# Moving a fourteenth table from gathers to the one-hot lookup, with re-paired tables, three gather groups per tile and a new step order

A Trainium2 kernel in raw Bass, reviewed for correctness before it was run.

## The reference

~~~python
import numpy as np
import jax
import jax.numpy as jnp
def _softmax(x, axis=-1):
    return jax.nn.softmax(x, axis=axis)
def _gelu(x):
    return jax.nn.gelu(x, approximate=True)
def _silu(x):
    return jax.nn.silu(x)
def _sigmoid(x):
    return jax.nn.sigmoid(x)
def _layernorm(x, axis=-1, eps=1e-05):
    m = jnp.mean(x, axis=axis, keepdims=True)
    v = jnp.var(x, axis=axis, keepdims=True)
    return (x - m) / jnp.sqrt(v + eps)
def _scatter_add(tgt, idx, src, axis=0):
    return tgt.at[idx].add(src)
def _segment_sum(src, seg, n):
    return jax.ops.segment_sum(src, seg, n)
kernel_name = 'mk_dlrm_tower_d1_rec_r8_766735'
def setup_inputs(seed: int=0):
    np.random.seed(seed)
    _w = jnp.asarray
    def _rec_inputs():
        import jax
        import jax.numpy as jnp
        _tk = jax.random.key(seed)
        ids = jnp.stack([jax.random.randint(jax.random.fold_in(_tk, 200 + f), (512,), 0, v, jnp.int32) for f, v in enumerate([12500, 125000, 1250, 12500, 1000, 1000, 1000, 12500, 12500, 1250, 12500, 1250, 1000, 1250, 1250, 1250, 1000, 12500, 1250, 12500, 12500, 1250, 1250, 1000, 1250, 1250])], axis=1)
        tbl_0 = 0.05 * jax.random.normal(jax.random.fold_in(_tk, 500 + 0), (12500, 128), jnp.float32)
        tbl_1 = 0.05 * jax.random.normal(jax.random.fold_in(_tk, 500 + 1), (125000, 128), jnp.float32)
        tbl_2 = 0.05 * jax.random.normal(jax.random.fold_in(_tk, 500 + 2), (1250, 128), jnp.float32)
        tbl_3 = 0.05 * jax.random.normal(jax.random.fold_in(_tk, 500 + 3), (12500, 128), jnp.float32)
        tbl_4 = 0.05 * jax.random.normal(jax.random.fold_in(_tk, 500 + 4), (1000, 128), jnp.float32)
        tbl_5 = 0.05 * jax.random.normal(jax.random.fold_in(_tk, 500 + 5), (1000, 128), jnp.float32)
        tbl_6 = 0.05 * jax.random.normal(jax.random.fold_in(_tk, 500 + 6), (1000, 128), jnp.float32)
        tbl_7 = 0.05 * jax.random.normal(jax.random.fold_in(_tk, 500 + 7), (12500, 128), jnp.float32)
        tbl_8 = 0.05 * jax.random.normal(jax.random.fold_in(_tk, 500 + 8), (12500, 128), jnp.float32)
        tbl_9 = 0.05 * jax.random.normal(jax.random.fold_in(_tk, 500 + 9), (1250, 128), jnp.float32)
        tbl_10 = 0.05 * jax.random.normal(jax.random.fold_in(_tk, 500 + 10), (12500, 128), jnp.float32)
        tbl_11 = 0.05 * jax.random.normal(jax.random.fold_in(_tk, 500 + 11), (1250, 128), jnp.float32)
        tbl_12 = 0.05 * jax.random.normal(jax.random.fold_in(_tk, 500 + 12), (1000, 128), jnp.float32)
        tbl_13 = 0.05 * jax.random.normal(jax.random.fold_in(_tk, 500 + 13), (1250, 128), jnp.float32)
        tbl_14 = 0.05 * jax.random.normal(jax.random.fold_in(_tk, 500 + 14), (1250, 128), jnp.float32)
        tbl_15 = 0.05 * jax.random.normal(jax.random.fold_in(_tk, 500 + 15), (1250, 128), jnp.float32)
        tbl_16 = 0.05 * jax.random.normal(jax.random.fold_in(_tk, 500 + 16), (1000, 128), jnp.float32)
        tbl_17 = 0.05 * jax.random.normal(jax.random.fold_in(_tk, 500 + 17), (12500, 128), jnp.float32)
        tbl_18 = 0.05 * jax.random.normal(jax.random.fold_in(_tk, 500 + 18), (1250, 128), jnp.float32)
        tbl_19 = 0.05 * jax.random.normal(jax.random.fold_in(_tk, 500 + 19), (12500, 128), jnp.float32)
        tbl_20 = 0.05 * jax.random.normal(jax.random.fold_in(_tk, 500 + 20), (12500, 128), jnp.float32)
        tbl_21 = 0.05 * jax.random.normal(jax.random.fold_in(_tk, 500 + 21), (1250, 128), jnp.float32)
        tbl_22 = 0.05 * jax.random.normal(jax.random.fold_in(_tk, 500 + 22), (1250, 128), jnp.float32)
        tbl_23 = 0.05 * jax.random.normal(jax.random.fold_in(_tk, 500 + 23), (1000, 128), jnp.float32)
        tbl_24 = 0.05 * jax.random.normal(jax.random.fold_in(_tk, 500 + 24), (1250, 128), jnp.float32)
        tbl_25 = 0.05 * jax.random.normal(jax.random.fold_in(_tk, 500 + 25), (1250, 128), jnp.float32)
        _rk = jax.random.fold_in(_tk, 7)
        r_dense = -0.000520686 + 1.00062 * jax.random.normal(jax.random.fold_in(_rk, 101), (512, 128), jnp.float32)
        W_top1 = 0.0456912 * jax.random.normal(jax.random.fold_in(_tk, 801), (479, 512), jnp.float32)
        W_top2 = 0.0441942 * jax.random.normal(jax.random.fold_in(_tk, 802), (512, 256), jnp.float32)
        W_top3 = 0.0625 * jax.random.normal(jax.random.fold_in(_tk, 803), (256, 1), jnp.float32)
        b_top1 = jnp.zeros((512,), jnp.float32)
        b_top2 = jnp.zeros((256,), jnp.float32)
        return (r_dense, ids, tbl_0, tbl_1, tbl_2, tbl_3, tbl_4, tbl_5, tbl_6, tbl_7, tbl_8, tbl_9, tbl_10, tbl_11, tbl_12, tbl_13, tbl_14, tbl_15, tbl_16, tbl_17, tbl_18, tbl_19, tbl_20, tbl_21, tbl_22, tbl_23, tbl_24, tbl_25, W_top1, b_top1, W_top2, b_top2, W_top3)
    r_dense, ids, tbl_0, tbl_1, tbl_2, tbl_3, tbl_4, tbl_5, tbl_6, tbl_7, tbl_8, tbl_9, tbl_10, tbl_11, tbl_12, tbl_13, tbl_14, tbl_15, tbl_16, tbl_17, tbl_18, tbl_19, tbl_20, tbl_21, tbl_22, tbl_23, tbl_24, tbl_25, W_top1, b_top1, W_top2, b_top2, W_top3 = _rec_inputs()
    def _L0_rec_setup():
        import jax, jax.numpy as jnp
        import numpy as np
        B, NUM_EMBS, D = (2048, 26, 128)
        key = jax.random.key(seed)
        k1, k2 = jax.random.split(key)
        dense = jax.random.normal(k1, (B, D), dtype=jnp.float32)
        embs = jax.random.normal(k2, (B, NUM_EMBS, D), dtype=jnp.float32)
        return {'dense': dense, 'embs': embs}
    _L0_rec_all = _L0_rec_setup()
    _L0_rec_in = {k: v for k, v in _L0_rec_all.items() if k in ()}
    del _L0_rec_all
    return {'r_dense': r_dense, 'ids': ids, 'tbl_0': tbl_0, 'tbl_1': tbl_1, 'tbl_2': tbl_2, 'tbl_3': tbl_3, 'tbl_4': tbl_4, 'tbl_5': tbl_5, 'tbl_6': tbl_6, 'tbl_7': tbl_7, 'tbl_8': tbl_8, 'tbl_9': tbl_9, 'tbl_10': tbl_10, 'tbl_11': tbl_11, 'tbl_12': tbl_12, 'tbl_13': tbl_13, 'tbl_14': tbl_14, 'tbl_15': tbl_15, 'tbl_16': tbl_16, 'tbl_17': tbl_17, 'tbl_18': tbl_18, 'tbl_19': tbl_19, 'tbl_20': tbl_20, 'tbl_21': tbl_21, 'tbl_22': tbl_22, 'tbl_23': tbl_23, 'tbl_24': tbl_24, 'tbl_25': tbl_25, 'W_top1': W_top1, 'b_top1': b_top1, 'W_top2': W_top2, 'b_top2': b_top2, 'W_top3': W_top3}
def reference(r_dense, ids, tbl_0, tbl_1, tbl_2, tbl_3, tbl_4, tbl_5, tbl_6, tbl_7, tbl_8, tbl_9, tbl_10, tbl_11, tbl_12, tbl_13, tbl_14, tbl_15, tbl_16, tbl_17, tbl_18, tbl_19, tbl_20, tbl_21, tbl_22, tbl_23, tbl_24, tbl_25, W_top1, b_top1, W_top2, b_top2, W_top3):
    import jax
    import jax.numpy as jnp
    def _L0_rec_ref(dense, embs):
        import jax, jax.numpy as jnp
        import numpy as np
        B, NUM_EMBS, D = (2048, 26, 128)
        T = jnp.concatenate([dense[:, None, :], embs], axis=1)
        N = T.shape[1]
        Z = jnp.einsum('bnd,bmd->bnm', T, T)
        iu0, iu1 = jnp.triu_indices(N, k=1)
        return Z[:, iu0, iu1]
    e = jnp.stack([tbl_0[ids[:, 0]], tbl_1[ids[:, 1]], tbl_2[ids[:, 2]], tbl_3[ids[:, 3]], tbl_4[ids[:, 4]], tbl_5[ids[:, 5]], tbl_6[ids[:, 6]], tbl_7[ids[:, 7]], tbl_8[ids[:, 8]], tbl_9[ids[:, 9]], tbl_10[ids[:, 10]], tbl_11[ids[:, 11]], tbl_12[ids[:, 12]], tbl_13[ids[:, 13]], tbl_14[ids[:, 14]], tbl_15[ids[:, 15]], tbl_16[ids[:, 16]], tbl_17[ids[:, 17]], tbl_18[ids[:, 18]], tbl_19[ids[:, 19]], tbl_20[ids[:, 20]], tbl_21[ids[:, 21]], tbl_22[ids[:, 22]], tbl_23[ids[:, 23]], tbl_24[ids[:, 24]], tbl_25[ids[:, 25]]], axis=1)
    z = _L0_rec_ref(r_dense, e)
    z = z.reshape(z.shape[0], -1)
    h = jnp.concatenate([z, r_dense], axis=1)
    h = jnp.maximum(h @ W_top1 + b_top1, 0.0)
    h = jnp.maximum(h @ W_top2 + b_top2, 0.0)
    y = h @ W_top3
    return y
_drawn_inputs = setup_inputs
def setup_inputs(seed=0):
    import zlib
    import numpy as np
    out = dict(_drawn_inputs(seed))
    spreads = {'b_top1': (0.0, 0.1), 'b_top2': (0.0, 0.1)}
    factors = {}
    for name, (base, spread) in spreads.items():
        noise = np.random.default_rng([zlib.crc32(name.encode()), seed]).standard_normal(out[name].shape)
        drawn = base * np.exp(spread * noise) if base else spread * noise
        out[name] = jnp.asarray(drawn.astype(out[name].dtype))
    for name, factor in factors.items():
        out[name] = (out[name] * factor).astype(out[name].dtype)
    return out
~~~

## The kernel before

This version passed the check below.

~~~python
from contextlib import ExitStack
import concourse.bass as bass
from concourse import mybir
P = 128
BATCH = 512
TILES = BATCH // P
D = 128
SIZES = [12500, 125000, 1250, 12500, 1000, 1000, 1000, 12500, 12500, 1250, 12500, 1250, 1000, 1250, 1250, 1250, 1000,
         12500, 1250, 12500, 12500, 1250, 1250, 1000, 1250, 1250]
FIELDS = len(SIZES)
PLACES = FIELDS + 1
PAD = 32
SAMPLES = 4
H1 = 512
H2 = 256
ONEHOT = [4, 5, 6, 12, 16, 2, 9, 11, 13, 14, 15, 18, 21]
K_OH = len(ONEHOT)
OH_ROWS = P
OH_CHUNKS = [-(-SIZES[f] // OH_ROWS) for f in ONEHOT]
KINDS = sorted(set(OH_CHUNKS))
MOST = max(OH_CHUNKS)
TABLES = 5
VECTOR_ROWS = [(2, 1), (2, 3), (3, 1), (3, 3)]
IDS = 6
HEADED = 2
HEAD = 3
PARTS = 3
HOTS = 8
SINGLES = 3
GROUP = 4
CHUNKS_PER_ROW = 3
CHUNKS_BEHIND = 14
GATHER_AFTER = {41: ("gram", 4)}
ACT_EVERY = 5
ACT_TABLES = [4, 6, 7, 8, 9, 10, 11, 12]
DENSE_AFTER = 5
COPIED_AFTER = 8
ROWS_AFTER = {4: [(0, 0)], 5: [(0, 1)], 6: [(0, 2)], 7: [(0, 3)], 8: [(1, 0)], 9: [(1, 1)], 10: [(1, 2)], 11: [(1, 3)]}
GATHERED = [f for f in range(FIELDS) if f not in ONEHOT]
PLACE_FIELDS = ONEHOT + GATHERED
FIRST = 1 + K_OH
ROW_TILES = TILES
LOOKUP_BANKS = 6
GROUPS = [(a, min(4, PLACES - a)) for a in range(FIRST, PLACES, 4)]
CHUNKS = 3
QUADS = P // PAD
LOW = FIELDS - QUADS * CHUNKS
SMALL = LOW - QUADS * CHUNKS
HIGH_ROWS = [LOW + CHUNKS * (g + 1) for g in range(QUADS)]
LOW_ROWS = [LOW - CHUNKS * g for g in range(QUADS)]
LOW_AT = [PAD - n for n in LOW_ROWS]
SMALL_AT = [PAD * (QUADS - SMALL + n) + HIGH_ROWS[QUADS - SMALL + n] for n in range(SMALL)]
MOVES = QUADS + SMALL
SCALAR_MOVES = 2
SHARED_MOVES = 3
PIECES = H2 // P
BLOCKS = H1 // P
BIAS_AT = PAD + HIGH_ROWS[1]
HALVES = 2
COUPLE = 2
COUPLED = PAD + FIELDS
GRAM_BANKS = 4
BANK = 512
QH = P // SAMPLES // HALVES
ACT_SAMPLES = 2
WARM_UP = 19
LOW_PARTS = {(i, 5 if i < SINGLES else 4 if OH_CHUNKS[i] == 8 else 6): (i + 1, 0, OH_CHUNKS[i + 1])
             for i in range(1, K_OH - 1)}
LOW_PARTS.update({(0, 0): (0, 0, HEAD), (0, 4): (0, HEAD, OH_CHUNKS[0]), (0, 5): (1, 0, HEAD),
                  (1, 1): (1, HEAD, OH_CHUNKS[1])})
def timeline():
    steps = []
    for i in range(K_OH):
        steps.append(("onehot", 0, i))
        steps += [("rows", t, g) for t, g in ROWS_AFTER.get(i, [])]
    steps += [("burst", 0, 0), ("gram", 0, 0), ("rows", 2, 0), ("rows", 2, 1), ("burst", 0, 1), ("gram", 0, 1),
              ("rows", 2, 2), ("dense", 0, 0), ("burst", 1, 0), ("gram", 1, 0), ("rows", 2, 3), ("burst", 1, 1),
              ("gram", 1, 1), ("layer1", 0, 0), ("layer1", 0, 1), ("rows", 3, 0), ("layer2", 0, 0), ("dense", 1, 0),
              ("layer1", 1, 0), ("layer1", 1, 1), ("rows", 3, 1), ("layer2", 1, 0), ("burst", 2, 0), ("gram", 2, 0),
              ("rows", 3, 2), ("burst", 2, 1), ("gram", 2, 1), ("rows", 3, 3), ("dense", 2, 0), ("burst", 3, 0),
              ("gram", 3, 0), ("burst", 3, 1), ("gram", 3, 1), ("layer1", 2, 0), ("layer1", 2, 1), ("dense", 3, 0),
              ("layer2", 2, 0), ("layer1", 3, 0), ("layer2", 3, 0), ("turn", 0, 0), ("layer3", 3, 0)]
    return steps
STEPS = timeline()
def banks_filled(step):
    return sum(kind == "rows" for kind, _, _ in STEPS[:STEPS.index(step) + 1])
def rows_copied(n, vector):
    made = [(t, g) for kind, t, g in STEPS if kind == "rows"][:n]
    return sum((step in VECTOR_ROWS) == vector for step in made)
def first_hot(i):
    return sum(OH_CHUNKS[:i])
def ends_group(k):
    return k % GROUP == GROUP - 1 or k + 1 in [first_hot(i + 1) for i in range(K_OH)]
def groups_used(n):
    return sum(ends_group(k) for k in range(n - 1)) + 1
def chunks_first(j):
    return min(j * CHUNKS_PER_ROW - CHUNKS_BEHIND, first_hot(K_OH))
def split_parts(i, c):
    return i + min(i, HEADED) + (1 if i >= HEADED or c < HEAD else 2)
def by_both(t, u):
    return t == TILES - 1 and u % 2 == 1
def units_ready(t, u):
    if by_both(t, u):
        return u // 2 + 1
    return t + 1 + (u // 2 if t == TILES - 1 else 0)
def pair_of(i):
    return i if i < SINGLES else i - (i - SINGLES) % 2
def field_of(i, c):
    return i if i < SINGLES else pair_of(i) + c % 2
def row_chunk(i, c):
    return c if i < SINGLES else (i - pair_of(i)) * OH_CHUNKS[i] // 2 + c // 2
def looked_up(f):
    return first_hot(f + 1 if f < SINGLES else pair_of(f) + 2)
def ids_slot(f):
    return f if f < SINGLES else (f - SINGLES + IDS - 2) % IDS
def ids_free(f):
    return max(SINGLES - 1, f - IDS + 2)
TABLE_OF = [i for i in range(K_OH) for _ in range(OH_CHUNKS[i])]
HOT_FIRST = [k for k, i in enumerate(TABLE_OF) if i < SINGLES or (k - first_hot(i)) % 2 == 0]
def hot_width(m):
    return 1 if TABLE_OF[HOT_FIRST[m]] < SINGLES else 2
def by_scalar(m):
    i = TABLE_OF[HOT_FIRST[m]]
    if i < SINGLES:
        return m % ACT_EVERY == ACT_EVERY - 1
    return i in ACT_TABLES and HOT_FIRST[m] + 2 == first_hot(i + 1)
def hots_made(m, scalar):
    return sum(by_scalar(x) == scalar for x in range(m + 1))
def dlrm_tower(nc, dense, ids, ids_oh, tbls, small, w1, w2, tail, ends, out):
    f32, f32r, i32 = mybir.dt.float32, mybir.dt.float32r, mybir.dt.int32
    ALU, ACT = mybir.AluOpType, mybir.ActivationFunctionType
    with ExitStack() as ctx:
        def sb(name, shape, dt=f32):
            return ctx.enter_context(nc.sbuf_tensor(name, shape, dt))
        def pb(name, shape):
            return ctx.enter_context(nc.psum_tensor(name, shape, f32))
        def sem(name):
            return ctx.enter_context(nc.semaphore(name))
        idx = sb("idx", [P, TILES, len(GATHERED)], i32)
        dense_t = sb("dense_t", [D, BATCH])
        rows = sb("rows", [P, ROW_TILES, len(GATHERED), D])
        XT = sb("XT", [P, BATCH, PAD])
        Zt = sb("Zt", [P, TILES, CHUNKS, P])
        w1_sb = sb("w1_sb", [P, CHUNKS + 1, H1])
        w2_sb = sb("w2_sb", [P, BLOCKS, H2])
        tail_sb = sb("tail_sb", [P, 2, PIECES])
        ident = sb("ident", [P, P])
        ends_sb = sb("ends_sb", [P, 2, H2])
        y_column = sb("y_column", [P, TILES - 1])
        y = sb("y", [1, P])
        y_rows = sb("y_rows", [TILES - 1, P])
        ids_bc = sb("ids_bc", [OH_ROWS, IDS, BATCH], i32)
        rownum_i = sb("rownum_i", [OH_ROWS, len(KINDS), MOST], i32)
        rownum = sb("rownum", [OH_ROWS, len(KINDS), MOST])
        minus_row = sb("minus_row", [OH_ROWS, len(KINDS), MOST])
        table = sb("table", [OH_ROWS, TABLES, MOST * D])
        t_hi = sb("t_hi", [OH_ROWS, PARTS, MOST * D], f32r)
        t_lo = sb("t_lo", [OH_ROWS, PARTS, MOST * D], f32r)
        hot = sb("hot", [OH_ROWS, HOTS, BATCH], f32r)
        apart = sb("apart", [OH_ROWS, 2, 2 * BATCH])
        Zlow = table.rearrange("p t w -> p (t w)")[0:LOW, 0:2 * LOW * P].rearrange("p (t n b) -> p t n b", t=2, n=LOW)
        past_low = table.rearrange("p t w -> p (t w)")[:, 2 * LOW * P:2 * LOW * P + 2 * H2]
        h2 = past_low[:, 0:H2].rearrange("p (v b) -> p v b", v=PIECES)
        h2_sum_sb = past_low[:, H2:2 * H2]
        h1 = apart[:, :, 0:H1].rearrange("p t (u b) -> p t u b", b=P)
        tp = pb("tp", [P, 2, BATCH])
        work = pb("work", [P, LOOKUP_BANKS, BANK])
        gr = work[:, 0:GRAM_BANKS, :].rearrange("p (h k) (q n) -> p h (k q) n", h=HALVES, n=COUPLE * PAD)
        l2 = work[:, GRAM_BANKS, :]
        l1 = work[:, GRAM_BANKS + 1, :].rearrange("p (u b) -> p u b", b=P)
        idx_in, dense_in, w1_in, w2_in = sem("idx_in"), sem("dense_in"), sem("w1_in"), sem("w2_in")
        ids_in = [sem(f"ids_in{i}") for i in range(K_OH)]
        tail_in = [sem(f"tail_in{i}") for i in range(HEADED)]
        table_in = [sem(f"table_in{i}") for i in range(K_OH)]
        rows_in = [[sem(f"rows_in{t}_{g}") for g in range(len(GROUPS))] for t in range(TILES)]
        low_in = [sem(f"low_in{t}") for t in range(TILES)]
        tail_in_last, ends_in = sem("tail_in_last"), sem("ends_in")
        low_in_pool, y_out = sem("low_in_pool"), sem("y_out")
        ident_zero, ident_ready, xt_ready, zt_ready = (
            sem("ident_zero"), sem("ident_ready"), sem("xt_ready"), sem("zt_ready"))
        iota_ready, rownum_ready = sem("iota_ready"), sem("rownum_ready")
        hi_ready, lo_ready, apart_ready = sem("hi_ready"), sem("lo_ready"), sem("apart_ready")
        hot_dve, hot_act, hot_used = sem("hot_dve"), sem("hot_act"), sem("hot_used")
        lookup_copied, last_copied, dense_copied = sem("lookup_copied"), sem("last_copied"), sem("dense_copied")
        lookup_dve = sem("lookup_dve")
        tp_full, tp_act, tp_dve = sem("tp_full"), sem("tp_act"), sem("tp_dve")
        gram_full, gram_dve, gram_act = sem("gram_full"), sem("gram_dve"), sem("gram_act")
        burst_done = sem("burst_done")
        low_dve, low_act = sem("low_dve"), sem("low_act")
        l1_part, l1_full, h1_ready, l2_full = sem("l1_part"), sem("l1_full"), sem("h1_ready"), sem("l2_full")
        h1_act, h2_act = sem("h1_act"), sem("h2_act")
        h2_sum, h2_ready, l3_full, y_ready = sem("h2_sum"), sem("h2_ready"), sem("l3_full"), sem("y_ready")
        turn_full, rows_ready, last_ready = sem("turn_full"), sem("rows_ready"), sem("last_ready")
        def lookup_bank(i):
            return work[:, (i - K_OH) % LOOKUP_BANKS, :]
        def l1_block(t, u):
            if t < TILES - 1:
                return l1[:, u, :]
            if u < COUPLE:
                return tp[:, u, 0:P]
            return work[:, u - COUPLE, 0:P]
        def l2_block(t, v):
            if t < TILES - 1:
                return l2[:, 0:H2] if t < TILES - 2 else work[:, GRAM_BANKS + 1, 0:H2]
            return work[:, GRAM_BANKS - 1 - v, 0:P]
        l3 = tp[0:1, 0, P:2 * P]
        y_turned = tp[0:TILES - 1, 1, P:2 * P]
        block = ctx.enter_context(nc.Block())
        def low_stars(queue, t, quadrants, moved):
            queue.wait_ge(low_dve, HALVES * (t + 1))
            queue.wait_ge(low_act, HALVES * (t + 1))
            queue.wait_ge(zt_ready, 1)
            for g in quadrants:
                n = LOW_ROWS[g]
                queue.dma_start(Zt[PAD * g + LOW_AT[g]:PAD * (g + 1), t, :, :].rearrange("n c b -> n (c b)"),
                                Zlow[0:n, t % 2, n - CHUNKS:n, :].rearrange("n c b -> n (c b)")).then_inc(moved, 16)
        @block.sync
        def _(sp):
            def table_ids(i):
                n = 1 if i < SINGLES else 2
                if i >= SINGLES + 2:
                    sp.wait_ge(hot_used, groups_used(first_hot(ids_free(i))))
                sp.dma_start(ids_bc[:, ids_slot(i):ids_slot(i) + n, :],
                             ids_oh[i:i + n, :, :].rearrange("f p b -> p f b")).then_inc(ids_in[i], 16)
            sp.dma_start(idx[:], ids.rearrange("p (t f) -> p t f", t=TILES)).then_inc(idx_in, 16)
            table_ids(0)
            for i in range(K_OH):
                n = OH_CHUNKS[i]
                if i >= TABLES:
                    sp.wait_ge(lo_ready, split_parts(i - TABLES, MOST))
                for part, (c0, c1) in enumerate([(0, HEAD), (HEAD, n)] if i < HEADED else [(0, n)]):
                    if i == 0 and part == 0:
                        continue
                    sp.dma_start(table[:, i % TABLES, c0 * D:c1 * D],
                                 small[i][:, c0 * D:c1 * D]).then_inc(table_in[i] if part == 0 else tail_in[i], 16)
                if i > 0 and pair_of(i) == i:
                    table_ids(i)
                if i == DENSE_AFTER:
                    sp.dma_start(dense_t[:], dense).then_inc(dense_in, 16)
            sp.dma_start(w1_sb[:], w1).then_inc(w1_in, 16)
            sp.dma_start(w2_sb[:], w2.rearrange("(j p) k -> p j k", p=P)).then_inc(w2_in, 16)
            sp.dma_start(tail_sb[:], tail).then_inc(tail_in_last, 16)
            sp.dma_start(ends_sb[:], ends.broadcast_to((P, 2 * H2)).rearrange("p (e k) -> p e k", e=2)).then_inc(ends_in, 16)
            for t in range(TILES):
                low_stars(sp, t, range(QUADS - (SHARED_MOVES if t == TILES - 1 else SCALAR_MOVES)), low_in[t])
                for n, at in enumerate(SMALL_AT):
                    sp.dma_start(Zt[at:at + 1, t, n:SMALL, :],
                                 Zlow[n:n + 1, t % 2, n:SMALL, :]).then_inc(low_in[t], 16)
            sp.wait_ge(rows_ready, 1)
            sp.dma_start(out[0:(TILES - 1) * P, :].rearrange("(t p) o -> t (p o)", t=TILES - 1), y_rows[:]).then_inc(y_out, 16)
            sp.wait_ge(last_ready, 1)
            sp.dma_start(out[(TILES - 1) * P:BATCH, :].rearrange("p o -> o p"), y[:]).then_inc(y_out, 16)
            sp.wait_ge(y_out, 16 * 2)
        @block.gpsimd
        def _(pool):
            nc.gpsimd.memset(ident[:], 0.0).then_inc(ident_zero, 1)
            for v, n in enumerate(KINDS):
                nc.gpsimd.iota(rownum_i[:, v, :], pattern=[[1, MOST]], base=0,
                               channel_multiplier=n).then_inc(iota_ready, 1)
            pool.wait_ge(ident_zero, 1)
            nc.gpsimd.affine_select(out=ident[:], in_=ident[:], compare_op=ALU.not_equal, fill=1.0, base=0,
                                    pattern=[[-1, P]], channel_multiplier=1).then_inc(ident_ready, 1)
            nc.gpsimd.memset(Zt[:], 1.0).then_inc(zt_ready, 1)
            def row_turn(j):
                if 0 < chunks_first(j) and chunks_first(j - 1) < first_hot(K_OH):
                    pool.wait_ge(hot_used, groups_used(chunks_first(j)))
                if j in GATHER_AFTER:
                    kind, n = GATHER_AFTER[j]
                    if kind == "burst":
                        pool.wait_ge(burst_done, n)
                    else:
                        pool.wait_ge(gram_full, n)
            pool.wait_ge(idx_in, 16)
            for t in range(TILES):
                for g, (a, n) in enumerate(GROUPS):
                    for place in range(a, a + n):
                        f = PLACE_FIELDS[place - 1]
                        row_turn(t * len(GATHERED) + place - FIRST)
                        nc.gpsimd.indirect_dma_start(
                            rows[:, t, place - FIRST, :], None, tbls[f],
                            bass.IndirectOffsetOnAxis(ap=idx[:, t, place - FIRST:place - FIRST + 1], axis=0)).then_inc(rows_in[t][g], 16)
            low_stars(nc.gpsimd, TILES - 1, range(QUADS - SHARED_MOVES, QUADS), low_in_pool)
        @block.tensor
        def _(pe):
            banks, halves = 0, 0
            def from_dense(t, u):
                nc.tensor.matmul(l1_block(t, u), w1_sb[:, CHUNKS, u * P:(u + 1) * P], dense_t[:, t * P:(t + 1) * P],
                                 start=t == TILES - 1 or u == 0, stop=False)
            def from_pairs(t, u):
                for c in range(CHUNKS):
                    last = nc.tensor.matmul(l1_block(t, u), w1_sb[:, c, u * P:(u + 1) * P],
                                            Zt[:, t, c, :], start=False,
                                            stop=c == CHUNKS - 1 and (t == TILES - 1 or u == BLOCKS - 1))
                return last
            def couples(t, i, half, first, end):
                for q in range(first, end):
                    for s in range(0, SAMPLES, COUPLE):
                        b = t * P + (i * SAMPLES + s) * QH + COUPLE * q
                        last = nc.tensor.matmul(gr[PAD * s:PAD * s + COUPLED, half, q, 0:COUPLE * FIELDS],
                                                XT[:, b:b + COUPLE, :].rearrange("d s n -> d (s n)")[:, 0:COUPLED],
                                                XT[:, b:b + COUPLE, 1:PLACES], start=True, stop=True)
                return last
            def rows_moved(n):
                if rows_copied(n, False):
                    pe.wait_ge(tp_act, rows_copied(n, False))
                if rows_copied(n, True):
                    pe.wait_ge(tp_dve, rows_copied(n, True))
            pe.wait_ge(ident_ready, 1)
            for _ in range(WARM_UP):
                nc.tensor.transpose(l1[:, 0, :], ident[:], ident[:])
            for kind, t, i in STEPS:
                tile = slice(t * P, (t + 1) * P)
                bank = banks % 2
                if kind == "rows":
                    if banks >= 2:
                        rows_moved(banks - 1)
                    banks += 1
                if kind == "rows":
                    a, n = GROUPS[i]
                    pe.wait_ge(rows_in[t][i], 16 * n)
                    for j in range(n):
                        last = nc.tensor.transpose(tp[:, bank, j * P:(j + 1) * P],
                                                   rows[:, t, a + j - FIRST, :], ident[:])
                    last.then_inc(tp_full, 1)
                elif kind == "onehot":
                    n = OH_CHUNKS[i]
                    if i + 1 >= LOOKUP_BANKS and pair_of(i) == i:
                        pe.wait_ge(lookup_copied, i - LOOKUP_BANKS + 2)
                    for c in range(n):
                        k = first_hot(i) + c
                        if c == 0 or (i < HEADED and c == HEAD):
                            pe.wait_ge(hi_ready, split_parts(i, c))
                            pe.wait_ge(lo_ready, split_parts(i, c))
                        if k in HOT_FIRST:
                            m = HOT_FIRST.index(k)
                            pe.wait_ge(hot_act if by_scalar(m) else hot_dve, hots_made(m, by_scalar(m)))
                        bank = lookup_bank(field_of(i, c))
                        nc.tensor.matmul(bank, t_hi[:, i % PARTS, c * D:(c + 1) * D], hot[:, k % HOTS, :],
                                         start=row_chunk(i, c) == 0, stop=False)
                        last = nc.tensor.matmul(bank, t_lo[:, i % PARTS, c * D:(c + 1) * D],
                                                hot[:, k % HOTS, :], start=False, stop=row_chunk(i, c) == n - 1)
                        if ends_group(k):
                            last.then_inc(hot_used, 1)
                elif kind == "burst":
                    rows_moved(banks_filled(("rows", t, len(GROUPS) - 1)))
                    if halves == 0:
                        pe.wait_ge(lookup_copied, K_OH - 2)
                        pe.wait_ge(last_copied, 1)
                        pe.wait_ge(lookup_dve, 1)
                        pe.wait_ge(dense_copied, 1)
                        pe.wait_ge(xt_ready, 1)
                    if halves >= HALVES:
                        pe.wait_ge(gram_dve, halves - HALVES + 1)
                        pe.wait_ge(gram_act, halves - HALVES + 1)
                    couples(t, i, halves % HALVES, 0, QH // 2).then_inc(burst_done, 1)
                elif kind == "gram":
                    couples(t, i, halves % HALVES, QH // 2, QH).then_inc(gram_full, 1)
                    halves += 1
                elif kind == "dense":
                    if t == 0:
                        pe.wait_ge(lookup_copied, K_OH - 1)
                        pe.wait_ge(lookup_dve, 2)
                        pe.wait_ge(w1_in, 16)
                        pe.wait_ge(dense_in, 16)
                    elif t < TILES - 1:
                        pe.wait_ge(h1_ready, t)
                    else:
                        pe.wait_ge(gram_dve, HALVES * TILES - 1)
                        pe.wait_ge(gram_act, HALVES * TILES - 1)
                        rows_moved(banks)
                    for u in range(BLOCKS):
                        from_dense(t, u)
                elif kind == "layer1" and t == TILES - 1:
                    pe.wait_ge(gram_dve, HALVES * TILES)
                    pe.wait_ge(gram_act, HALVES * TILES)
                    pe.wait_ge(low_in[t], 16 * (MOVES - SHARED_MOVES))
                    pe.wait_ge(low_in_pool, 16 * SHARED_MOVES)
                    for u in range(BLOCKS):
                        from_pairs(t, u).then_inc(l1_full, 1)
                elif kind == "layer1":
                    if i == 0:
                        pe.wait_ge(gram_dve, HALVES * (t + 1))
                        pe.wait_ge(gram_act, HALVES * (t + 1))
                        pe.wait_ge(low_in[t], 16 * MOVES)
                    for u in range(i * BLOCKS // 2, (i + 1) * BLOCKS // 2):
                        last = from_pairs(t, u)
                    last.then_inc(l1_part, 1)
                elif kind == "layer2" and t < TILES - 1:
                    if t == 0:
                        pe.wait_ge(w2_in, 16)
                    elif t == 1:
                        pe.wait_ge(y_ready, 1)
                    pe.wait_ge(h1_ready, t + 1)
                    for u in range(BLOCKS):
                        last = nc.tensor.matmul(l2_block(t, 0), h1[:, t % 2, u, :], w2_sb[:, u, :], start=u == 0,
                                                stop=u == BLOCKS - 1)
                    last.then_inc(l2_full, 1)
                elif kind == "layer2":
                    for v in range(PIECES):
                        for u in range(BLOCKS):
                            if by_both(t, u):
                                pe.wait_ge(h1_act, units_ready(t, u))
                            else:
                                pe.wait_ge(h1_ready, units_ready(t, u))
                            last = nc.tensor.matmul(l2_block(t, v), w2_sb[:, u, v * P:(v + 1) * P],
                                                    h1[:, t % 2, u, :], start=u == 0, stop=u == BLOCKS - 1)
                        last.then_inc(l2_full, 1)
                elif kind == "layer3":
                    for v in range(PIECES):
                        if v == 0:
                            pe.wait_ge(h2_ready, 1)
                        else:
                            pe.wait_ge(h2_act, 1)
                        last = nc.tensor.matmul(l3, tail_sb[:, 1, v:v + 1], h2[:, v, :], start=v == 0,
                                                stop=v == PIECES - 1)
                    last.then_inc(l3_full, 1)
                elif kind == "turn":
                    pe.wait_ge(y_ready, TILES - 1)
                    nc.tensor.transpose(y_turned, y_column[:], ident[:]).then_inc(turn_full, 1)
        def column(s):
            return s % COUPLE * FIELDS
        def copy_low(copy, t, h, half, s):
            first = h * SAMPLES * QH + s // COUPLE * COUPLE * QH + s % COUPLE
            end = first + COUPLE * QH - 1
            return copy(Zlow[:, t % 2, :, first:end:COUPLE],
                        gr[PAD * s:PAD * s + LOW, half, :, column(s):column(s) + LOW].rearrange("n q m -> n m q"))
        def copy_high(copy, t, h, half, s):
            first = h * SAMPLES * QH + s // COUPLE * COUPLE * QH + s % COUPLE
            end = first + COUPLE * QH - 1
            for g, n in enumerate(HIGH_ROWS):
                last = copy(Zt[PAD * g:PAD * g + n, t, :, first:end:COUPLE],
                            gr[PAD * s:PAD * s + n, half, :, column(s) + n - CHUNKS:column(s) + n].rearrange("n q c -> n c q"))
            return last
        def copy_rows(copy, t, g):
            a, n = GROUPS[g]
            bank = (banks_filled(("rows", t, g)) - 1) % 2
            return copy(XT[:, t * P:(t + 1) * P, a:a + n],
                        tp[:, bank, 0:n * P].rearrange("p (n b) -> p b n", n=n))
        @block.scalar
        def _(act):
            halves = 0
            def high_part(i, c0, c1):
                act.wait_ge(tail_in[i] if i < HEADED and c0 else table_in[i], 16)
                if i >= PARTS:
                    act.wait_ge(hot_used, groups_used(first_hot(i - PARTS + 1)))
                nc.scalar.copy(t_hi[:, i % PARTS, c0 * D:c1 * D],
                               table[:, i % TABLES, c0 * D:c1 * D]).then_inc(hi_ready, 1)
            mine = [m for m in range(len(HOT_FIRST)) if by_scalar(m)]
            def mine_in(i):
                return [m for m in mine if TABLE_OF[HOT_FIRST[m]] == i]
            def distance(j):
                k, n = HOT_FIRST[mine[j]], hot_width(mine[j])
                i = TABLE_OF[k]
                f = field_of(i, 0)
                act.wait_ge(ids_in[f], 16)
                act.wait_ge(rownum_ready, 2)
                if j >= 2:
                    act.wait_ge(hot_act, j - 1)
                c = row_chunk(i, k - first_hot(i))
                nc.scalar.activation(apart[:, j % 2, 0:n * BATCH].rearrange("p (f b) -> p f b", f=n),
                                     ids_bc[:, ids_slot(f):ids_slot(f) + n, :], ACT.Abs,
                                     bias=minus_row[:, KINDS.index(OH_CHUNKS[i]), c:c + 1]).then_inc(apart_ready, 1)
            def one_hot(m):
                j = mine.index(m)
                k, n = HOT_FIRST[m], hot_width(m)
                act.wait_ge(apart_ready, j + 1)
                if k >= HOTS:
                    act.wait_ge(hot_used, groups_used(k + n - HOTS))
                nc.scalar.activation(hot[:, k % HOTS:k % HOTS + n, :],
                                     apart[:, j % 2, 0:n * BATCH].rearrange("p (f b) -> p f b", f=n), ACT.Relu, bias=1.0,
                                     scale=-1.0).then_inc(hot_act, 1)
                if 0 < j < len(mine) - 1:
                    distance(j + 1)
            def copy_lookups(f):
                act.wait_ge(hot_used, groups_used(looked_up(f)))
                if f == K_OH - 1:
                    nc.scalar.copy(XT[:, 0:P, 1 + f], lookup_bank(f)[:, 0:P]).then_inc(last_copied, 1)
                    nc.scalar.copy(XT[:, P:BATCH, 1 + f], lookup_bank(f)[:, P:BATCH]).then_inc(lookup_copied, 1)
                else:
                    nc.scalar.copy(XT[:, :, 1 + f], lookup_bank(f)).then_inc(lookup_copied, 1)
            nc.scalar.dma_start(table[:, 0, 0:HEAD * D], small[0][:, 0:HEAD * D]).then_inc(table_in[0], 16)
            high_part(0, 0, HEAD)
            distance(0)
            high_part(0, HEAD, OH_CHUNKS[0])
            one_hot(mine_in(0)[0])
            high_part(1, 0, HEAD)
            distance(1)
            high_part(1, HEAD, OH_CHUNKS[1])
            for kind, t, i in STEPS:
                if kind == "onehot":
                    rest = mine_in(i)[1:]
                    if rest and i < HEADED:
                        one_hot(rest[0])
                    if i + 1 < SINGLES:
                        one_hot(mine_in(i + 1)[0])
                    if i + 2 < K_OH:
                        high_part(i + 2, 0, OH_CHUNKS[i + 2])
                    if i >= SINGLES:
                        for m in mine_in(i):
                            one_hot(m)
                    if 0 < i <= SINGLES:
                        copy_lookups(i - 1)
                    elif i > SINGLES + 1:
                        copy_lookups(i - 2)
                    if i == K_OH - 1:
                        copy_lookups(i)
                elif kind == "gram":
                    if halves == 0:
                        act.wait_ge(zt_ready, 1)
                    if i == 0 and t >= 2:
                        act.wait_ge(low_in[t - 2], 16 * MOVES)
                    act.wait_ge(gram_full, halves + 1)
                    first, second = range(SAMPLES - ACT_SAMPLES, SAMPLES)
                    copy_low(nc.scalar.copy, t, i, halves % HALVES, first)
                    copy_low(nc.scalar.copy, t, i, halves % HALVES, second).then_inc(low_act, 1)
                    if t == TILES - 1 and i == 1:
                        copy_high(nc.scalar.copy, t, 0, (halves - 1) % HALVES, second).then_inc(gram_act, 1)
                    copy_high(nc.scalar.copy, t, i, halves % HALVES, first)
                    if t < TILES - 1 or i == 1:
                        copy_high(nc.scalar.copy, t, i, halves % HALVES, second).then_inc(gram_act, 1)
                    if t < TILES - 1 and i == 1:
                        low_stars(nc.scalar, t, range(QUADS - SCALAR_MOVES, QUADS), low_in[t])
                    halves += 1
                elif kind == "rows" and (t, i) not in VECTOR_ROWS:
                    act.wait_ge(tp_full, banks_filled((kind, t, i)))
                    copy_rows(nc.scalar.copy, t, i).then_inc(tp_act, 1)
                elif kind == "layer1" and t == TILES - 1:
                    act.wait_ge(l2_full, t - 1)
                    for u in range(1, BLOCKS, 2):
                        act.wait_ge(l1_full, 1 + u)
                        nc.scalar.activation(h1[:, t % 2, u, :], l1_block(t, u), ACT.Relu).then_inc(h1_act, 1)
                elif kind == "layer2" and t == TILES - 1:
                    act.wait_ge(tail_in_last, 16)
                    act.wait_ge(l2_full, t + PIECES)
                    nc.scalar.activation(h2[:, 1, :], l2_block(t, 1), ACT.Relu,
                                         bias=tail_sb[:, 0, 1:2]).then_inc(h2_act, 1)
        @block.vector
        def _(dve):
            halves = 0
            nc.vector.memset(XT[:, :, PLACES:PAD], 0.0).then_inc(xt_ready, 1)
            dve.wait_ge(iota_ready, len(KINDS))
            nc.vector.tensor_copy(rownum[:], rownum_i[:]).then_inc(rownum_ready, 1)
            nc.vector.tensor_scalar(minus_row[:], rownum_i[:], -1.0, None, ALU.mult).then_inc(rownum_ready, 1)
            dve.wait_ge(rownum_ready, 2)
            def low_part(i, c0, c1):
                dve.wait_ge(hi_ready, split_parts(i, c0))
                if i >= PARTS:
                    dve.wait_ge(hot_used, groups_used(first_hot(i - PARTS + 1)))
                nc.vector.tensor_tensor(t_lo[:, i % PARTS, c0 * D:c1 * D], table[:, i % TABLES, c0 * D:c1 * D],
                                        t_hi[:, i % PARTS, c0 * D:c1 * D].bitcast(f32),
                                        ALU.subtract).then_inc(lo_ready, 1)
            def end_tile(t):
                if t == 0:
                    dve.wait_ge(ends_in, 16)
                else:
                    dve.wait_ge(y_ready, t)
                dve.wait_ge(l2_full, t + 1)
                nc.vector.tensor_tensor(h2_sum_sb[:], l2_block(t, 0), ends_sb[:, 0, :], ALU.add).then_inc(h2_sum, 1)
                dve.wait_ge(h2_sum, t + 1)
                nc.vector.scalar_tensor_tensor(out=h2_sum_sb[:], in0=h2_sum_sb[:], scalar=0.0, in1=ends_sb[:, 1, :],
                                               op0=ALU.max, op1=ALU.mult,
                                               accum_out=y_column[:, t:t + 1]).then_inc(y_ready, 1)
            low_part(*LOW_PARTS[0, 0])
            for kind, t, i in STEPS:
                if kind == "onehot":
                    f = field_of(i, 0)
                    dve.wait_ge(ids_in[f], 16)
                    n = 1 if i < SINGLES else 2
                    for c in range(0, OH_CHUNKS[i], n):
                        if (i, c) in LOW_PARTS and i + c:
                            low_part(*LOW_PARTS[i, c])
                        k = first_hot(i) + c
                        if not by_scalar(HOT_FIRST.index(k)):
                            if k >= HOTS:
                                dve.wait_ge(hot_used, groups_used(k + n - HOTS))
                            v, at = KINDS.index(OH_CHUNKS[i]), row_chunk(i, c)
                            nc.vector.tensor_scalar(hot[:, k % HOTS:k % HOTS + n, :], ids_bc[:, ids_slot(f):ids_slot(f) + n, :],
                                                    rownum[:, v, at:at + 1], None,
                                                    ALU.is_equal).then_inc(hot_dve, 1)
                    if i == K_OH - 1:
                        dve.wait_ge(hot_used, groups_used(looked_up(i - 1)))
                        nc.vector.tensor_copy(XT[:, 0:P, i], lookup_bank(i - 1)[:, 0:P]).then_inc(lookup_dve, 1)
                        nc.vector.tensor_copy(XT[:, P:BATCH, i], lookup_bank(i - 1)[:, P:BATCH]).then_inc(lookup_dve, 1)
                    if i == COPIED_AFTER:
                        dve.wait_ge(dense_in, 16)
                        nc.vector.tensor_copy(XT[:, :, 0], dense_t[:]).then_inc(dense_copied, 1)
                elif kind == "rows" and (t, i) in VECTOR_ROWS:
                    dve.wait_ge(tp_full, banks_filled((kind, t, i)))
                    copy_rows(nc.vector.tensor_copy, t, i).then_inc(tp_dve, 1)
                elif kind == "gram":
                    if halves == 0:
                        dve.wait_ge(zt_ready, 1)
                    if i == 0 and t >= 2:
                        dve.wait_ge(low_in[t - 2], 16 * MOVES)
                    dve.wait_ge(gram_full, halves + 1)
                    first, second = range(SAMPLES - ACT_SAMPLES)
                    copy_low(nc.vector.tensor_copy, t, i, halves % HALVES, first)
                    copy_low(nc.vector.tensor_copy, t, i, halves % HALVES, second).then_inc(low_dve, 1)
                    if t == TILES - 1 and i == 1:
                        copy_high(nc.vector.tensor_copy, t, 0, (halves - 1) % HALVES, second).then_inc(gram_dve, 1)
                    copy_high(nc.vector.tensor_copy, t, i, halves % HALVES, first)
                    if t < TILES - 1 or i == 1:
                        copy_high(nc.vector.tensor_copy, t, i, halves % HALVES, second).then_inc(gram_dve, 1)
                    halves += 1
                elif kind == "layer1" and i == (1 if t < TILES - 1 else 0):
                    if t >= 2:
                        dve.wait_ge(l2_full, t - 1)
                    if t < TILES - 1:
                        dve.wait_ge(l1_part, 2 * (t + 1))
                        nc.vector.tensor_scalar(h1[:, t % 2, :, :], l1[:], 0.0, None, ALU.max).then_inc(h1_ready, 1)
                    else:
                        for u in range(0, BLOCKS, 2):
                            dve.wait_ge(l1_full, 1 + u)
                            nc.vector.tensor_scalar(h1[:, t % 2, u, :], l1_block(t, u), 0.0, None,
                                                    ALU.max).then_inc(h1_ready, 1)
                            if u == 0:
                                end_tile(TILES - 2)
                elif kind == "layer2" and t < TILES - 2:
                    end_tile(t)
                elif kind == "layer2" and t == TILES - 1:
                    dve.wait_ge(tail_in_last, 16)
                    dve.wait_ge(l2_full, t + 1)
                    nc.vector.tensor_scalar(h2[:, 0, :], l2_block(t, 0), tail_sb[:, 0, 0:1], 0.0,
                                            ALU.add, ALU.max).then_inc(h2_ready, 1)
                elif kind == "layer3":
                    dve.wait_ge(l3_full, 1)
                    nc.vector.tensor_copy(y[:], l3).then_inc(last_ready, 1)
                elif kind == "turn":
                    dve.wait_ge(turn_full, 1)
                    nc.vector.tensor_copy(y_rows[:], y_turned).then_inc(rows_ready, 1)
def kernel(**inputs):
    import numpy as np
    import concourse.bacc as bacc
    from concourse import mybir as mb
    from concourse.bass_utils import run_bass_kernel_spmd as run
    nc = bacc.Bacc("TRN2", target_bir_lowering=False, num_devices=1)
    place_of = {0: 0, **{f + 1: 1 + i for i, f in enumerate(PLACE_FIELDS)}}
    top1 = np.asarray(inputs["W_top1"])
    w1 = np.zeros((P, CHUNKS + 1, H1), top1.dtype)
    pairs = [sorted((place_of[n], place_of[m])) for n in range(PLACES) for m in range(n + 1, PLACES)]
    for row, (n, m) in enumerate(pairs):
        if m > LOW:
            g, c = divmod(m - LOW - 1, CHUNKS)
            w1[PAD * g + n, c] = top1[row]
        elif m > SMALL:
            g, c = divmod(m - SMALL - 1, CHUNKS)
            g = QUADS - 1 - g
            w1[PAD * g + LOW_AT[g] + n, c] = top1[row]
        else:
            w1[SMALL_AT[n], m - 1] = top1[row]
    w1[BIAS_AT, CHUNKS - 1] = np.asarray(inputs["b_top1"])
    w1[:, CHUNKS] = top1[len(pairs):]
    ids = np.asarray(inputs["ids"])
    arrays = {"dense": np.asarray(inputs["r_dense"]).T, "ids": ids[:, GATHERED].reshape(TILES, P, -1).transpose(1, 0, 2).reshape(P, -1), "ids_oh": np.broadcast_to(ids[:, ONEHOT].T[:, None, :], (K_OH, OH_ROWS, BATCH)), "w1": w1, "w2": inputs["W_top2"],
              "tail": np.stack([np.asarray(inputs["b_top2"]).reshape(PIECES, P).T,
                                np.asarray(inputs["W_top3"]).reshape(PIECES, P).T], axis=1),
              "ends": np.concatenate([np.asarray(inputs["b_top2"]).reshape(1, H2),
                                      np.asarray(inputs["W_top3"]).reshape(1, H2)], axis=1)}
    arrays.update({f"tbl_{f}": inputs[f"tbl_{f}"] for f in GATHERED})
    chunks = []
    for i, f in enumerate(ONEHOT):
        padded = np.zeros((OH_ROWS * OH_CHUNKS[i], D), np.asarray(inputs[f"tbl_{f}"]).dtype)
        padded[:SIZES[f]] = np.asarray(inputs[f"tbl_{f}"])
        chunks.append(padded.reshape(OH_ROWS, OH_CHUNKS[i], D))
    for i, n in enumerate(OH_CHUNKS):
        if i < SINGLES:
            table = chunks[i]
        else:
            f = pair_of(i)
            part = slice((i - f) * n // 2, (i - f + 1) * n // 2)
            table = np.stack([chunks[f][:, part], chunks[f + 1][:, part]], axis=2)
        arrays[f"small_{i}"] = table.reshape(OH_ROWS, n * D)
    arrays = {n: np.ascontiguousarray(a) for n, a in arrays.items()}
    aps = {n: nc.dram_tensor(n, a.shape, mb.dt.from_np(a.dtype), kind="ExternalInput").ap() for n, a in arrays.items()}
    out = nc.dram_tensor("y_out_dram", (BATCH, 1), mb.dt.float32, kind="ExternalOutput").ap()
    dlrm_tower(nc, aps["dense"], aps["ids"], aps["ids_oh"], {f: aps[f"tbl_{f}"] for f in GATHERED},
               [aps[f"small_{i}"] for i in range(K_OH)], aps["w1"], aps["w2"], aps["tail"], aps["ends"], out)
    r = run(nc, [arrays], core_ids=[0])
    return r.results[0]["y_out_dram"]
~~~

## The change

Table 23 (1000 rows) leaves the indirect gathers and joins the one-hot matmul lookups. That gives fourteen one-hot tables and twelve gathered fields, which fill exactly three groups of four per batch tile. With two single tables instead of three, the other twelve form six pairs of equal chunk count, and the id slots, the ScalarE share of the one-hots and the row-transpose schedule are retuned to match. Fewer gathers, transposes and row copies should shorten the kernel.

~~~diff
--- before.py
+++ after.py
@@ -12,31 +12,31 @@
 PAD = 32
 SAMPLES = 4
 H1 = 512
 H2 = 256
-ONEHOT = [4, 5, 6, 12, 16, 2, 9, 11, 13, 14, 15, 18, 21]
+ONEHOT = [4, 5, 6, 12, 16, 23, 2, 9, 11, 13, 14, 15, 18, 21]
 K_OH = len(ONEHOT)
 OH_ROWS = P
 OH_CHUNKS = [-(-SIZES[f] // OH_ROWS) for f in ONEHOT]
 KINDS = sorted(set(OH_CHUNKS))
 MOST = max(OH_CHUNKS)
 TABLES = 5
-VECTOR_ROWS = [(2, 1), (2, 3), (3, 1), (3, 3)]
+VECTOR_ROWS = [(2, 1), (3, 1)]
 IDS = 6
 HEADED = 2
 HEAD = 3
 PARTS = 3
 HOTS = 8
-SINGLES = 3
+SINGLES = 2
 GROUP = 4
 CHUNKS_PER_ROW = 3
 CHUNKS_BEHIND = 14
-GATHER_AFTER = {41: ("gram", 4)}
+GATHER_AFTER = {46: ("gram", 4)}
 ACT_EVERY = 5
-ACT_TABLES = [4, 6, 7, 8, 9, 10, 11, 12]
+ACT_TABLES = [3, 5, 6, 7, 8, 9, 10, 11, 12, 13]
 DENSE_AFTER = 5
 COPIED_AFTER = 8
-ROWS_AFTER = {4: [(0, 0)], 5: [(0, 1)], 6: [(0, 2)], 7: [(0, 3)], 8: [(1, 0)], 9: [(1, 1)], 10: [(1, 2)], 11: [(1, 3)]}
+ROWS_AFTER = {4: [(0, 0)], 5: [(0, 1)], 6: [(0, 2)], 7: [(1, 0)], 8: [(1, 1)], 9: [(1, 2)], 11: [(2, 0)]}
 GATHERED = [f for f in range(FIELDS) if f not in ONEHOT]
 PLACE_FIELDS = ONEHOT + GATHERED
 FIRST = 1 + K_OH
 ROW_TILES = TILES
@@ -72,13 +72,13 @@
     steps = []
     for i in range(K_OH):
         steps.append(("onehot", 0, i))
         steps += [("rows", t, g) for t, g in ROWS_AFTER.get(i, [])]
-    steps += [("burst", 0, 0), ("gram", 0, 0), ("rows", 2, 0), ("rows", 2, 1), ("burst", 0, 1), ("gram", 0, 1),
-              ("rows", 2, 2), ("dense", 0, 0), ("burst", 1, 0), ("gram", 1, 0), ("rows", 2, 3), ("burst", 1, 1),
+    steps += [("burst", 0, 0), ("gram", 0, 0), ("rows", 2, 1), ("burst", 0, 1), ("gram", 0, 1),
+              ("rows", 2, 2), ("dense", 0, 0), ("burst", 1, 0), ("gram", 1, 0), ("burst", 1, 1),
               ("gram", 1, 1), ("layer1", 0, 0), ("layer1", 0, 1), ("rows", 3, 0), ("layer2", 0, 0), ("dense", 1, 0),
               ("layer1", 1, 0), ("layer1", 1, 1), ("rows", 3, 1), ("layer2", 1, 0), ("burst", 2, 0), ("gram", 2, 0),
-              ("rows", 3, 2), ("burst", 2, 1), ("gram", 2, 1), ("rows", 3, 3), ("dense", 2, 0), ("burst", 3, 0),
+              ("rows", 3, 2), ("burst", 2, 1), ("gram", 2, 1), ("dense", 2, 0), ("burst", 3, 0),
               ("gram", 3, 0), ("burst", 3, 1), ("gram", 3, 1), ("layer1", 2, 0), ("layer1", 2, 1), ("dense", 3, 0),
               ("layer2", 2, 0), ("layer1", 3, 0), ("layer2", 3, 0), ("turn", 0, 0), ("layer3", 3, 0)]
     return steps
 STEPS = timeline()
@@ -113,9 +113,9 @@
     return first_hot(f + 1 if f < SINGLES else pair_of(f) + 2)
 def ids_slot(f):
     return f if f < SINGLES else (f - SINGLES + IDS - 2) % IDS
 def ids_free(f):
-    return max(SINGLES - 1, f - IDS + 2)
+    return max(2, f - IDS + 2)
 TABLE_OF = [i for i in range(K_OH) for _ in range(OH_CHUNKS[i])]
 HOT_FIRST = [k for k, i in enumerate(TABLE_OF) if i < SINGLES or (k - first_hot(i)) % 2 == 0]
 def hot_width(m):
     return 1 if TABLE_OF[HOT_FIRST[m]] < SINGLES else 2
~~~

## The check

The check is the build for the chip, then a run in the instruction-level simulator with its race detector on. The run must end, and the outputs must be finite and agree with the reference within bounds. The ways it can end:

A. it passes
B. a data race: two accesses to the same memory (SBUF, PSUM or DRAM) that nothing orders, a PSUM bank conflict among them
C. a semaphore race: a wait that different increments can meet, or an increment or clear that is not ordered with a wait and can change what the wait sees
D. deadlock or hang: instructions wait on each other for ever, whether the build finds the cycle, the simulator stops, or the run times out
E. NaN or inf turns up in an output or on the way
F. wrong values: finite, but they differ from the reference by more than the check allows
G. a read of memory that was never written or still holds another tile's data, or an access out of bounds
H. the build refuses the kernel: no space, an operand or instruction that the hardware rules do not allow, or a check of the builder such as low-precision accumulation
I. the chip stops the program with an error

## The review, before the run

**Derived sizes.** `OH_CHUNKS` is six 8s and eight 10s, so `first_hot` runs 0, 8, 16, 24, 32, 40, 48, 58, … 118, 128. With `SINGLES = 2` the pairs are (2,3), (4,5), (6,7) … (12,13). Each pair has equal, even chunk counts, as `row_chunk` and the host-side stacking need. `FIRST` = 15 and `GROUPS` = (15,4), (19,4), (23,4). `rows` shrinks by 2 KiB per partition and the semaphore total drops by two.

**Id slots (most parity-sensitive).** `ids_slot` gives 0, 1 for the singles, then (2,3)→4,5; (4,5)→0,1; (6,7)→2,3; (8,9)→4,5; (10,11)→0,1; (12,13)→2,3.
- Pair 4 overwrites tables 0 and 1, and `max(2, f - IDS + 2)` makes it wait for `first_hot(2)`. The old `SINGLES - 1` would have given 1, one table too early.
- Pairs 8, 10 and 12 wait for tables below 4, 6 and 8, which are exactly their predecessors.
- `hot_used` implies both the DVE and the ACT reads of the ids, because PE waits on `hot_dve` and `hot_act`.

**PSUM lookup banks.** `(i - K_OH) % 6` maps tables 0..13 to 4,5,0,1,2,3,4,5,0,1,2,3,4,5.
- Waits at i = 6, 8, 10, 12 are `lookup_copied` ≥ 2, 4, 6, 8, which cover the previous users i-6 and i-5. Pair 4 needs none, since banks 2 and 3 are fresh.
- ACT copies 0 and 1 at steps 1 and 2, nothing at 3, then i-2 from step 4, and 13 last. That makes 13 increments = `K_OH - 1`; DVE copies 12.
- The first burst's `K_OH - 2` = 12 covers 0..11, so gram banks 0–3 are free. `dense` 0 waits for 13 and `lookup_dve` 2 before bank 5 is written and before burst (1,0) reads the later halves.

**ACT one-hots.** `mine` starts m = 4, 9, 14, then the last pair of chunks of tables 3 and 5..13. `mine_in(2)` is empty, but `one_hot(mine_in(i + 1)[0])` is guarded by `i + 1 < SINGLES` and indexes only table 1. `rest[0]` at step 1 is 14. Every entry runs once and in order, so `hots_made` matches. `distance(3)` reads pair 2's ids, which SP loads without a wait. `distance(4)` needs only tables 0 and 1 finished.

**Hot ring.** `first_hot` of every table is even, so a two-wide write at `k % HOTS` never wraps. At k = 16 DVE waits for group 3 (chunk 11). No wait reaches past hots already made.

**Low and high parts.** The keys (1,5), (2,4) … (5,4), (6,6) … (12,6) are all visited by the step-2 loops, so every low part is issued once and in order. `split_parts` matches both sequences. The `t_hi`/`t_lo` reuse wait on `first_hot(i - 2)` and the table reuse wait on `lo_ready` hold through table 13 (slot 3).

**Row transposes.** There are twelve rows steps, each (t,g) once. DVE takes (2,1), #7 in bank 1, and (3,1), #10 in bank 0. #9 waits for `tp_act` 7 and `tp_dve` 1; #11 waits for 9 and 1; `dense` 3 waits for 10 and 2. Bursts use `len(GROUPS) - 1`, giving 3, 6, 9 and 12 rows.

**Gather pacing.** (2,0) after table 11 needs at most chunk 67 consumed, far below 108. j = 46 lies in (3,2) and waits for gram 4, which PE passes before rows (3,2). No cycle.

**Aliases.** `Zlow`, `h2` and `h2_sum_sb` now overlay tables 10–13. Their writes follow PE results that already waited on all `hi_ready` and `lo_ready`. `h1` over `apart` is ordered likewise.

**Numerics and layout.** `place_of` and `w1` are built from `PLACE_FIELDS`, so the new place order carries through. Table 23 gets the same hi/lo split as its peers.

Least trust: the ACT program order around steps 1–4, where the single-to-pair handover moved. Tracing it found no cycle and no missing copy.

Chances: A 92%, B 2%, C 1%, D 2%, E 0.5%, F 1%, G 0.5%, H 0.5%, I 0.5%.

Forecast: A.

## The result

The version passed the check. It also gave the right result on a Trainium2 chip.

## An earlier try

An earlier version of this change failed with a data race:

~~~text
RaceCondition: Single-core race (core 0)
WRITE(ids_bc) without proper synchronization with prior op READ(ids_bc) which is DVE instruction #17, but this WRITE is only synchronized with DVE instructions through #13. The current op is SDMA packets on HWDGE queue of SP (qSPDynamicHW) engines 0,1,2,3,4,5,6,7,8,9,10,11,12,13,14,15 (#10 on engine 0).
Prior Instruction I-1526 : DVE TensorScalarPtr wait:S[hot_used]>=1 out=[dt.float32r@hot_set+1536:[[4096, 128], [1, 512]]] in=[dt.int32@ids_bc_set+512:[[3072, 128], [1, 512]], dt.float32@rownum_set+3:[[20, 128], [1, 1]]] op0=AluOpType.is_equal reverse0=False op1=AluOpType.bypass reverse1=False apply_transpose=False is_tensor_scalar_addr=False is_scalar_tensor_tensor=False is_tensor_tensor_scan=False negate_second_output=False  update:S[hot_dve]++1
Current Instruction I-63 :  SP DMACopy wait:S[hot_used]>=2 out=[dt.int32@ids_bc_set:[[3072, 128], [512, 2], [1, 512]]] in=[dt.int32@ids_oh_set+262144:[[512, 128], [65536, 2], [1, 512]]] queue=qSPDynamicHW mode=Copy oob_is_err=True cce_op=AluOpType.bypass single_packet=False ant_dge_precooked=True  update:S[ids_in4]+=16
~~~

From that version to this one:

~~~diff
--- before.py
+++ after.py
@@ -114,7 +114,7 @@
 def ids_slot(f):
     return f if f < SINGLES else (f - SINGLES + IDS - 2) % IDS
 def ids_free(f):
-    return max(SINGLES - 1, f - IDS + 2)
+    return max(2, f - IDS + 2)
 TABLE_OF = [i for i in range(K_OH) for _ in range(OH_CHUNKS[i])]
 HOT_FIRST = [k for k, i in enumerate(TABLE_OF) if i < SINGLES or (k - first_hot(i)) % 2 == 0]
 def hot_width(m):
~~~

## Which parts matter

Each of these was run through the same check:

- the change without its part at lines 16 to 16 (from `ONEHOT = [4, 5, 6, 12, 16, 2, 9, 11, 13, 14, 15, 18, 21]`) of the kernel before: was refused by the build ("ValueError: all input arrays must have the same shape /   line 671, in kernel: table = np.stack([chunks[f][:, part], chunks[f + 1][:, part]], axis=2)")
- the change without its part at lines 23 to 23 (from `VECTOR_ROWS = [(2, 1), (2, 3), (3, 1), (3, 3)]`) of the kernel before: passed the check
- the change without its part at lines 29 to 29 (from `SINGLES = 3`) of the kernel before: was refused by the build ("ValueError: all input arrays must have the same shape /   line 671, in kernel: table = np.stack([chunks[f][:, part], chunks[f + 1][:, part]], axis=2)")

## Why

**Id slots.** `ids_bc` has six slots. With `SINGLES = 2`, `ids_slot` sends pair (4,5) back to slots 0 and 1, which hold the ids of tables 0 and 1. SP may overwrite them only after `sp.wait_ge(hot_used, groups_used(first_hot(ids_free(i))))`.

- In this version `ids_free(4)` is `max(2, f - IDS + 2)` = 2. `first_hot(2)` = 16 and `groups_used(16)` = 4, since groups end at chunks 3, 7, 11 and 15. SP therefore waits until PE has consumed chunk 15, the last of table 1.
- PE waits on `hot_dve` or `hot_act` for every one-hot write before the first matmul that reads it (once per chunk for the singles, once per two chunks for the pairs). The wait therefore also covers the DVE reads of the ids and the ACT reads behind `distance`.

The earlier try shows what one table less costs. There `max(SINGLES - 1, f - IDS + 2)` fell from 2 to 1 when `SINGLES` became 2. `first_hot(1)` = 8 and `groups_used(8)` = 2, which is the `wait:S[hot_used]>=2` in the message.

Counting DVE instructions from 1 gives the same picture:
- Three set-up instructions and the first `low_part` are 1 to 4. Table 0, with chunk 4 left to ACT and two more low parts inside it, takes 5 to 13, so #13 is chunk 7.
- Table 1 then gives chunk 8 (#14), a low part (#15), chunk 10 (#16; chunk 9 goes to ACT) and chunk 11 (#17).

The detector's reader, #17, reads `ids_bc_set+512`, slot 1. The write takes its source at `ids_oh_set+262144`, table 4. The constant had held only because the old `SINGLES - 1` happened to be 2. Changing that one line removed the fault.

The other pairs are safe. Pair 6 goes to slots 2 and 3, which are unused until then. Pairs 8, 10 and 12 wait for tables below 4, 6 and 8, and so cover the pair that last held their slots.

**Pairing.** Twelve tables follow the two singles, and the six 8-chunk tables come first, so no pair mixes 8 with 10 chunks. Both runs that broke this were refused at `np.stack`:
- Without the `ONEHOT` part, pair (4,5) mixes the two counts.
- Without the `SINGLES` part, pair (5,6) does.

`ONEHOT` and `SINGLES` must change together.

**Lookup banks.** `(i - K_OH) % LOOKUP_BANKS` puts tables 12 and 13 in banks 4 and 5 and tables 8 to 11 in banks 0 to 3. The burst and gram steps write banks 0 to 3, and the first burst starts on bank 0 after `pe.wait_ge(lookup_copied, K_OH - 2)`. That is 12, and ACT's first twelve copies are exactly tables 0 to 11. The first `dense` step waits for the thirteenth ACT copy and `lookup_dve` 2 before bank 5 is written. A copy dropped at the move from singles to pairs would leave these waits short; no run tried that (not run).

**Row transposes.** Twelve gathered fields give three groups per tile, so no step may name group 3. All twelve `rows` steps exist once. Restoring the old `VECTOR_ROWS` passed, because `(2, 3)` and `(3, 3)` match no step, and `rows_copied` counts only steps that exist. That edit was cleanup.

**Gather pacing.** Gather 46 belongs to `rows` (3,2) and waits for the fourth `gram_full`. PE issues gram (1,1) before it reaches that step, so the wait closes no cycle.

**Not settled.** `ROWS_AFTER`, the step list, `ACT_TABLES` and `GATHER_AFTER` were not reverted one by one (not run). Their safety rests on the code and on the pass as a whole. No run shown says whether the change is faster.

## On a chip

This version also gave the right result on a Trainium2 chip, so the simulator pass is not the only evidence. How many chip runs were made, and under what timing, is not shown. That the id-slot reuse holds under other timings rests on the `hot_used` wait in the code.

## The review in hindsight

The forecast was right. The deciding step was "`max(2, f - IDS + 2)` makes it wait for `first_hot(2)`. The old `SINGLES - 1` would have given 1, one table too early." That is the race the earlier try hit, found by working `ids_slot` and `ids_free` through with numbers. The bank and row-copy counts also hold.

There are two small flaws and one question of emphasis. Pair 6 is missing from the list of id waits; it is harmless, since slots 2 and 3 are fresh. The low-part key `(1, 5)` is said to be visited by a step-2 loop, but table 1 is a single and its loop steps by one. The closing line puts least trust in the ACT order around steps 1 to 4, while the earlier failure lay in the id slots, which the review itself had headed as the most parity-sensitive place.

## What to carry to other kernels

When a count such as `SINGLES` changes, look for every expression that uses it as a stand-in for another number. `SINGLES - 1` was a safe reuse floor only while it was at least 2. For each slot of a reused buffer, list the old occupant and turn the overwriting wait into the last consumer it covers, in actual semaphore values. Where a list and its grouping constant must agree, as `ONEHOT` and `SINGLES` do, check the shapes of each pair.
